# A change to a kernel

A Trainium2 kernel in raw Bass. Each change is traced through the code before it is run; then its result is given, and at the end why.

## The inputs

From the reference program:

~~~python
kernel_name = 'mk_flamingo_gated_d2_seqx_r8_79eb75'
~~~

The reference program's inputs, by name, type and shape:

~~~text
x: float32 [16, 128, 256]
ctx_2048: float32 [16, 128, 256]
g_xattn: float32 [2]
g_ffn: float32 [2]
L0_xattn_ssm_kernel: float32 [16, 256]
L0_xattn_D: float32 [16]
L0_ffn_w12: float32 [8, 256, 256]
L0_ffn_w3: float32 [8, 256, 128]
L0_ffn_router_w: float32 [8, 256]
L0_ffn_expert_bias: float32 [8]
L0_ffn_sw1: float32 [1024, 256]
L0_ffn_sw2: float32 [1024, 256]
L0_ffn_sw3: float32 [256, 1024]
L1_ffn_Wr: float32 [32, 256]
L1_ffn_br: float32 [32]
L1_ffn_W1: float32 [32, 128, 256]
L1_ffn_W2: float32 [32, 256, 128]
L1_ffn_Ws1: float32 [256, 256]
L1_ffn_Ws2: float32 [256, 256]
~~~

## The kernel

This version passes the check below. Parts that the changes do not touch are left out, as marked.

~~~python
from contextlib import ExitStack
import concourse.bass as bass
from concourse import mybir
F32 = mybir.dt.float32
F32R = mybir.dt.float32r
BF16 = mybir.dt.bfloat16
ALU = mybir.AluOpType
ACT = mybir.ActivationFunctionType
AX_X = mybir.AxisListType.X
P = 128
NB = 16
D = 256
T = NB * P
NH0, HD0 = 16, 8
NH1, HD1 = 16, 16
E0, E1 = 8, 32
U0 = 1024 // P + E0
U1 = E1 + 256 // P
TOP0, TOP1, G1, KG1 = 2, 6, 8, 4
SCALE1 = HD1 ** -0.5
ROUTE_SCALE = 2.5
BLK = 512
NBLK = T // BLK
BPB = BLK // P
EPS = 1e-5
FILL = -1.0e30
TAKEN = -2.0e30
S = 4
class Steps:
    def __init__(self, sem, start=0):
        self.sem, self.n = sem, start
    def up(self, ins, by=1):
        ins.then_inc(self.sem, by)
        self.n += by
        return self.n
def ap_of(view, offset, dims):
    return bass.AP(view.tensor, view.offset + offset, [list(view.ap[0])] + dims)
def build(nc, x, ctx_rev, ctx_rev_t, ctx_nat, ctx_nat_t, g_x, g_f, kpad, d_skip, wu0, rw0, eb0, wu1, rw1, br1,
          ident_c, anti_c, identb_c, rowmask_c, headmask_c, causal_c, out):
    top = ExitStack()
    with top:
        def sb(name, shape, dt=F32, ctx=top):
            return ctx.enter_context(nc.sbuf_tensor(name, shape, dt))
        def sem(name):
            return top.enter_context(nc.semaphore(name))
        bank = [top.enter_context(nc.psum_tensor(f"bank{i}", [P, 2, 512], F32)) for i in range(4)]
        def bk(i):
            return bank[i // 2][:, i % 2, :]
        X = sb("X", [P, NB, D])
        mv = sb("mv", [P, NB, 2])
        rstd = sb("rstd", [P, NB])
        ident = sb("ident", [P, P])
        tg = sb("tg", [P, 4])
        stats = sb("stats", [P, NB, 6])
        mhalf = sb("mhalf", [P, NB])
        vpe = sb("vpe", [P, NB])
# ... lines 57 to 68 left out
        def variances(dve, done, n, ready):
            for b in range(NB):
                last = dve.bn_aggr(mv[:, b, :], stats[:, b, :])
            last.then_inc(done, 1)
            dve.wait_ge(done, n + 1)
            dve.tensor_scalar(vpe[:], mv[:, :, 1], EPS, None, ALU.add).then_inc(ready, 1)
        def plain(eng):
            eng.sem_inc(s_held, 1)
        def rstd_part(phase):
            return sem(f"var_ready{phase}"), sem(f"rstd_ready{phase}")
        pa = ExitStack()
        with pa:
# ... lines 81 to 125 left out
            with nc.Block() as block:
                @block.sync
                def _(sp):
# ... lines 129 to 136 left out
                    for v in range(4):
                        src = bass.AP(kpad.tensor, kpad.offset + v * 384, [[1, P], [4 * 384, 4], [1, D]])
# ... lines 139 to 148 left out
                def _(pool):
# ... lines 150 to 170 left out
                def _(act):
# ... lines 172 to 190 left out
                    def operands(b, u, landed, has_next=True, values_landed=None):
# ... lines 192 to 206 left out
                        for blk in range(2):
                            dst = ap_of(VP[:, u, blk].rearrange("p a b -> p (a b)"), 0, [[P, 4], [40, 4], [1, 8]])
                            src = cRT[:, 1 - blk, bass.ds(b * P, P)].rearrange("p (g v i) -> p g v i", g=4, v=4)
# ... lines 210 to 235 left out
                def _(pe):
# ... lines 237 to 296 left out
                def _(dve):
                    dve.sem_inc(s_w, 2)
                    dve.sem_inc(s_xd, 2)
                    st = Steps(s_st)
# ... lines 301 to 314 left out
                    def decay(b, u, j):
# ... lines 316 to 320 left out
                        dve.tensor_tensor(W[:, j % 4, :, :], bank[j % 2][:, :, 0:384], TM[:, v, g:g + 2, :],
                                          ALU.mult).then_inc(s_w, 1)
                    def residual(b, u):
                        dve.wait_ge(s_a2, 4 * b + 12)
                        xb = X[:, bass.ds(b, 1), :].rearrange("p a d -> p (a d)")
                        dve.scalar_tensor_tensor(xb, acc_bank(u), tg[:, 0:1], xb, ALU.mult, ALU.add).then_inc(s_xd, 1)
                    def moments(b):
# ... lines 328 to 330 left out
                        dve.bn_stats(stats[:, bass.ds(b, 1), :].rearrange("p a d -> p (a d)"), xb).then_inc(s_sd, 1)
# ... lines 332 to 370 left out
        def feed_forward(tag, E, U, gated, rw, rbias, wu, gates, tgcol, route, final):
            WC = 768 if gated else 512
            HB = 2 if gated else 4
            LA = 1 if gated else 2
            WA = 2 if gated else 1
            YL = 0 if gated else 1
            NU = NBLK * U
            pf = ExitStack()
# ... lines 379 to 497 stand in the diff
                G = sb(f"G{tag}", [P, S, BLK], F32, pf)
                r = sb(f"r{tag}", [P, S, BLK], F32, pf)
                t = sb(f"t{tag}", [P, S, BLK], F32, pf)
                y = sb(f"y{tag}", [P, S, BLK], F32, pf)
                yhi = sb(f"yhi{tag}", [P, S, BLK], F32R, pf)
                ylo = sb(f"ylo{tag}", [P, S, BLK], F32R, pf)
                os_ = sb(f"os{tag}", [P, 2, BLK], F32, pf)
                s_wl = [sem(f"{tag}_w_loaded{i}") for i in range(S)]
                s_gl = [sem(f"{tag}_g_loaded{i}") for i in range(S)]
# ... lines 507 to 513 left out
                s_yl = sem(f"{tag}_y_lo")
                s_od = sem(f"{tag}_unit_out")
                s_os = sem(f"{tag}_out_scaled")
                s_ot = sem(f"{tag}_out_t")
                s_xa = sem(f"{tag}_x_added")
                s_xs = sem(f"{tag}_x_step")
# ... lines 520 to 559 stand in the diff
                                sp.dma_start(out.rearrange("(b p) d -> p b d", p=P)[:, blk * BPB:(blk + 1) * BPB, :],
                                             X[:, blk * BPB:(blk + 1) * BPB, :]).then_inc(s_fin, 16)
                            sp.wait_ge(s_fin, 16 * NBLK)
# ... lines 563 to 568 stand in the diff
                        def w_lo(blk, N, n, slot, landed):
                            pool.wait_ge(s_wh, N + 1)
                            pool.tensor_tensor(wlo[:, slot, :], wraw[:, slot, :], whi[:, slot, :].bitcast(F32),
                                               ALU.subtract).then_inc(s_wo, 1)
                        walk(pool, w_lo if gated else mult)
                    @block.scalar
                    def _(act):
                        def w_hi(N, slot, landed):
                            act.wait_ge(s_wl[slot], landed)
                            act.wait_ge(s_od, N + 1)
                            act.activation(whi[:, slot, :], wraw[:, slot, :], ACT.Copy).then_inc(s_wh, 1)
                        def y_hi(N, slot):
                            act.wait_ge(s_yd, N + S + 1)
                            act.wait_ge(s_od, N + 1)
                            act.activation(yhi[:, slot, :], y[:, slot, :], ACT.Copy).then_inc(s_yh, 1)
                        def hidden(N, slot, hb):
                            act.wait_ge(s_hd, N + 1)
                            act.wait_ge(s_yd, N + 1)
                            if gated:
                                act.activation(r[:, slot, :], bank[hb][:, 0, :], ACT.Silu).then_inc(s_ac, 1)
                            else:
                                act.activation(r[:, slot, :], bk(hb), ACT.Relu).then_inc(s_ac, 1)
                        def unit(blk, N, n, slot, landed):
                            def weights():
                                if not (is_int(N) and N + WA >= NU):
                                    w_hi(N + WA, (slot + WA) % S, landed + 16 * ((slot + WA) // S))
                            if not gated:
                                weights()
                            hidden(N, slot, slot % HB)
                            if gated:
                                weights()
                            if YL == 0:
                                y_hi(N, slot)
                            elif not (is_int(N) and N == 0):
                                y_hi(N - 1, (slot - 1) % S)
                        def epilogue(blk):
                            if YL == 1 and blk == NBLK - 1:
                                y_hi(NU - 1, (NU - 1) % S)
                            act.wait_ge(s_od, S + (blk + 1) * U)
                            if blk > 0:
                                act.wait_ge(s_ot, blk)
# ... lines 610 to 618 stand in the diff
                        dve.sem_inc(s_td, S)
                        dve.sem_inc(s_xa, 2)
                        def w_lo(N, slot):
                            dve.wait_ge(s_wh, N + 1)
                            dve.tensor_tensor(wlo[:, slot, :], wraw[:, slot, :], whi[:, slot, :].bitcast(F32),
                                              ALU.subtract).then_inc(s_wo, 1)
                        def y_lo(N, slot):
                            dve.wait_ge(s_yh, N + 1)
                            dve.tensor_tensor(ylo[:, slot, :], y[:, slot, :], yhi[:, slot, :].bitcast(F32),
                                              ALU.subtract).then_inc(s_yl, 1)
                        def unit(blk, N, n, slot, landed):
# ... lines 630 to 633 left out
                            if gated:
                                dve.tensor_tensor(t[:, slot, :], bank[slot % HB][:, 1, :], r[:, slot, :], ALU.mult).then_inc(s_td, 1)
                                dve.wait_ge(s_gl[slot], landed)
                                dve.wait_ge(s_td, N + S + 1)
                                dve.tensor_tensor(y[:, slot, :], t[:, slot, :], G[:, slot, :], ALU.mult).then_inc(s_yd, 1)
                            else:
                                dve.wait_ge(s_gl[slot], landed)
                                dve.tensor_tensor(t[:, slot, :], r[:, slot, :], G[:, slot, :], ALU.mult).then_inc(s_td, 1)
# ... lines 642 to 645 left out
                        def epilogue(blk):
                            if YL == 1 and blk == NBLK - 1:
                                y_lo(NU - 1, (NU - 1) % S)
                            dve.wait_ge(s_ot, blk + 1)
                            for i in range(2):
                                xv = X[:, blk * BPB + 2 * i:blk * BPB + 2 * i + 2, :].rearrange("p b d -> p (b d)")
                                last = dve.tensor_tensor(xv, acc(blk)[:, i, :], xv, ALU.add)
                            last.then_inc(s_xa, 1)
                            if not final:
# ... lines 655 to 663 stand in the diff
                        def h_prod(blk, N, slot):
                            pe.wait_ge(s_wo, S + N + 1)
                            if gated:
                                pe.wait_ge(s_td, N + S - HB + 1)
                            else:
                                pe.wait_ge(s_ac, N - HB + 1) if not (is_int(N) and N < HB) else None
# ... lines 670 to 677 left out
                                        m += 1
                            last.then_inc(s_hd, 1)
                        def o_prod(blk, N, n, slot):
                            pe.wait_ge(s_yl, N + 1)
                            first = is_int(n) and n == 0
# ... lines 683 to 688 stand in the diff
                                    last = pe.matmul(acc(blk)[:, c, :], w_[:, slot, wc], y_[:, slot, :],
                                                     start=(first and m == 0), stop=(end and m == 2), skip_group_check=True)
                            last.then_inc(s_od, 1)
                        def unit(blk, N, n, slot, landed):
                            if not (is_int(N) and N + LA >= NU):
                                nxt = blk + 1 if is_int(n) and n + LA >= U else blk
                                h_prod(nxt, N + LA, (slot + LA) % S)
                            o_prod(blk, N, n, slot)
                        def epilogue(blk):
                            pe.wait_ge(s_os, blk + 1)
                            for j in range(BPB):
                                for c in range(2):
# ... lines 701 to 785 stand in the diff
                step(dve.tensor_tensor(self.gm[:], self.gr[:, :, 0:G1], self.gd[:, :, 0:G1], ALU.not_equal))
                for k in range(E1 // G1):
                    last = dve.tensor_tensor(self.pd[:, :, 0:E1].rearrange("p b (g k) -> p b g k", k=E1 // G1)[:, :, :, k],
                                             q[:, :, :, k], self.gm[:], ALU.mult)
                step(last)
                top_k(dve, step, self.pd, self.rd, self.m8, E1, TOP1)
                step(dve.tensor_tensor(self.wt[:], self.rd[:, :, 0:E1], self.pd[:, :, 0:E1], ALU.not_equal))
                step(dve.tensor_tensor(self.wt[:], self.wt[:], self.sc[:], ALU.mult))
# ... lines 794 to 801 stand in the diff
            KT = sb("ctx_nat_t_sb", [P, 2, T], ctx=pc)
            headmask = sb("headmask", [P, 8], ctx=pc)
            causal = sb("causal", [P, 4, P], BF16, pc)
            identb = sb("identb", [P, P], BF16, pc)
            KP = sb("k_heads", [P, 2, 2, 8, P], ctx=pc)
            V = sb("v_slot", [P, 2, D + HD1], ctx=pc)
            xn = sb("xn_c", [P, 2, D], ctx=pc)
# ... lines 809 to 817 left out
            s_v, s_r = rstd_part("c")
            s_ag = sem("c_moments")
# ... lines 820 to 824 left out
            s_n = sem("c_normed")
# ... lines 826 to 846 left out
            with nc.Block() as block:
                @block.sync
                def _(sp):
                    sp.dma_start(headmask[:], headmask_c).then_inc(s_cc, 16)
                    sp.dma_start(causal[:], causal_c).then_inc(s_cc, 16)
                    sp.dma_start(identb[:], identb_c).then_inc(s_cc, 16)
                    for i in range(2):
                        ht = slice(T // 2 * i, T // 2 * (i + 1))
                        sp.dma_start(KT[:, :, ht], ctx_nat_t.rearrange("(c p) t -> p c t", p=P)[:, :, ht]).then_inc(s_cl[i], 16)
                    with sp.Fori(0, NB // 2) as i:
                        for u in range(2):
                            sp.wait_ge(s_pv, 8 * i + (4 * u + 4))
                            sp.dma_start(V[:, u, 0:D], ctx_nat[bass.ds(i * 2 * P + u * P, P), :]).then_inc(s_vl[u], 16)
                @block.gpsimd
                def _(pool):
                    pool.memset(V[:, :, D:D + HD1], 0.0).then_inc(s_vz, 1)
                    pool.wait_ge(s_v, 1)
                    pool.tensor_tensor(rstd[:], vpe[:], mhalf[:], ALU.pow).then_inc(s_r, 1)
                    def operands(b, u):
                        pool.wait_ge(s_s, 4 * b + 4)
                        for c in range(2):
                            last = pool.tensor_tensor(KP[:, u, c, :, :], KT[:, c, bass.ds(b * P, P)].unsqueeze(1).broadcast_to((P, 8, P)),
                                                      headmask[:].unsqueeze(2).broadcast_to((P, 8, P)), ALU.mult)
                        last.then_inc(s_kp, 1)
                    pool.wait_ge(s_cc, 48)
                    for i in range(2):
                        pool.wait_ge(s_cl[i], 16)
                        with pool.Fori(0, NB // 4) as j:
                            for u in range(2):
                                operands(8 * i + j * 2 + u, u)
                @block.tensor
                def _(pe):
# ... lines 879 to 952 left out
                def _(act):
# ... lines 954 to 974 left out
                def _(dve):
# ... lines 976 to 981 left out
                    def normed(b, u):
                        dve.wait_ge(s_xt, b + 1)
                        xb = X[:, bass.ds(b, 1), :].rearrange("p a d -> p (a d)")
                        dve.tensor_scalar(xn[:, u, :], xb, mv[:, bass.ds(b, 1), 0:1].rearrange("p a d -> p (a d)"),
                                          rstdq[:, bass.ds(b, 1)], ALU.subtract, ALU.mult).then_inc(s_n, 1)
# ... lines 987 to 1084 left out
~~~

## The check

Each version is built for the chip and then run in the instruction-level simulator with its race detector on. The run must end, and the outputs must be finite and agree with the reference within bounds. A version can fail by a data race, a semaphore race, a deadlock, NaN or inf, wrong values, a read of memory that it has not written, or a refusal by the build. The simulator fills memory that was never written with NaN and refuses most reads of bytes that still belong to an earlier tile. The race detector takes semaphore waits and drains, with what follows from them, as order. Queue order serves between TensorE's matmuls and transposes, except in the row-tile case below; on another engine it does not order a compute instruction's write after an earlier compute instruction's read, whatever the distance. It also counts as data races, when nothing orders them, two engines on one PSUM bank and 32-partition quadrant, reads included; two matmuls from different row tiles of one tiling mode into one bank and quadrant; and two Pool instructions in which different Q7 cores both read or both write the same 16 partitions, the cores being counted from each operand's start partition. A wait on an engine's compute instruction covers its earlier compute instructions. Most reads of SBUF or PSUM bytes last written under another tensor's name are refused, padding included.

## Change 1, to the kernel above

~~~diff
--- before.py
+++ after.py
@@ -379,119 +379,34 @@
             with pf:
                 xh = sb(f"xh{tag}", [P, 2, T], F32R, pf)
                 xl = sb(f"xl{tag}", [P, 2, T], F32R, pf)
-                pr = ExitStack()
-                with pr:
-                    xn = sb(f"xn{tag}", [P, BPB, D], F32, pr)
-                    rwf = sb(f"rwf{tag}", [P, 2, E], F32, pr)
-                    rwh = sb(f"rwh{tag}", [P, 2, E], F32R, pr)
-                    rwl = sb(f"rwl{tag}", [P, 2, E], F32R, pr)
-                    bias = sb(f"bias{tag}", [P, E], F32, pr)
-                    lts = sb(f"lts{tag}", [E, BLK], F32, pr)
-                    lg = sb(f"lg{tag}", [P, NB, E], F32, pr)
-                    gt = sb(f"gt{tag}", [P, NB, U], F32, pr)
-                    gts = sb(f"gts{tag}", [U, T], F32, pr)
-                    s_v, s_r = rstd_part(tag)
-                    s_ag = sem(f"{tag}_moments")
-                    s_rl = sem(f"{tag}_router_loaded")
-                    s_rw = sem(f"{tag}_router_split")
-                    s_n = sem(f"{tag}_normed")
-                    s_t = sem(f"{tag}_transposed")
-                    s_h = sem(f"{tag}_hi_ready")
-                    s_l = sem(f"{tag}_lo_ready")
-                    s_lt = sem(f"{tag}_logits_t")
-                    s_lc = sem(f"{tag}_logits_t_copied")
-                    s_lg = sem(f"{tag}_logits")
-                    s_lgc = sem(f"{tag}_logits_copied")
-                    s_sg = sem(f"{tag}_sigmoid")
-                    s_ro = sem(f"{tag}_route_step")
-                    s_gt = sem(f"{tag}_gates_ready")
-                    s_gT = sem(f"{tag}_gates_t")
-                    s_gc = sem(f"{tag}_gates_t_copied")
-                    s_gst = sem(f"{tag}_gates_stored")
-                    rt = route(pr, tag, lg, gt, bias, s_ro, s_sg)
-                    with nc.Block() as block:
-                        @block.sync
-                        def _(sp):
-                            sp.dma_start(rwf[:], rw.rearrange("(c p) e -> p c e", p=P)).then_inc(s_rl, 16)
-                            sp.dma_start(bias[:], rbias.partition_broadcast(P)).then_inc(s_rl, 16)
-                            sp.wait_ge(s_gc, 4)
-                            sp.dma_start(gates, gts[:]).then_inc(s_gst, 16)
-                            sp.wait_ge(s_gst, 16)
-                        @block.gpsimd
-                        def _(pool):
-                            pool.wait_ge(s_v, 1)
-                            pool.tensor_tensor(rstd[:], vpe[:], mhalf[:], ALU.pow).then_inc(s_r, 1)
-                        @block.tensor
-                        def _(pe):
-                            pe.sem_inc(s_t, 1)
-                            pe.wait_ge(s_rw, 4)
-                            with pe.Fori(0, NBLK) as k:
-                                pe.wait_ge(s_n, k + 1)
-                                pe.wait_ge(s_l, k + 1)
-                                for c in range(2):
-                                    for j in range(BPB):
-                                        last = pe.transpose(bk(c)[:, j * P:(j + 1) * P], xn[:, j, c * P:(c + 1) * P], ident[:])
-                                last.then_inc(s_t, 1)
-                                pe.wait_ge(s_h, k + 1)
-                                pe.wait_ge(s_l, k + 2)
-                                m = 0
-                                for c in range(2):
-                                    for w_, x_ in ((rwh, xh), (rwh, xl), (rwl, xh)):
-                                        last = pe.matmul(bk(2)[0:E, :], w_[:, c, :], x_[:, c, bass.ds(k * BLK, BLK)],
-                                                         start=(m == 0), stop=(m == 5))
-                                        m += 1
-                                last.then_inc(s_lt, 1)
-                                pe.wait_ge(s_lc, k + 1)
-                                pe.wait_ge(s_lgc, k + 1)
-                                plain(pe)
-                                for j in range(BPB):
-                                    last = pe.transpose(bk(3)[:, j * E:(j + 1) * E], lts[:, j * P:(j + 1) * P], ident[0:E, 0:E])
-                                last.then_inc(s_lg, 1)
-                            pe.wait_ge(s_gt, 1)
-                            for b in range(NB):
-                                last = pe.transpose(bk(4 + b // 4)[0:U, (b % 4) * P:(b % 4 + 1) * P], gt[:, b, :], ident[:])
-                                if b % 4 == 3:
-                                    last.then_inc(s_gT, 1)
-                        @block.scalar
-                        def _(act):
-                            act.wait_ge(s_rl, 32)
-                            act.activation(rwh[:].rearrange("p c e -> p (c e)"), rwf[:].rearrange("p c e -> p (c e)"), ACT.Copy).then_inc(s_rw, 1)
-                            with act.Fori(0, NBLK) as k:
-                                act.wait_ge(s_t, k + 2)
-                                for c in range(2):
-                                    last = act.activation(xh[:, c, bass.ds(k * BLK, BLK)], bk(c), ACT.Copy)
-                                last.then_inc(s_h, 1)
-                                act.wait_ge(s_lt, k + 1)
-                                act.activation(lts[:], bk(2)[0:E, :], ACT.Copy).then_inc(s_lc, 1)
-                            rt.scalar(act)
-                            for i in range(4):
-                                act.wait_ge(s_gT, i + 1)
-                                act.activation(gts[:, i * BLK:(i + 1) * BLK], bk(4 + i)[0:U, :], ACT.Copy).then_inc(s_gc, 1)
-                        @block.vector
-                        def _(dve):
-                            dve.sem_inc(s_l, 1)
-                            dve.sem_inc(s_lgc, 1)
-                            variances(dve, s_ag, 0, s_v)
-                            dve.wait_ge(s_rw, 1)
-                            dve.tensor_tensor(rwl[:], rwf[:], rwh[:].bitcast(F32), ALU.subtract).then_inc(s_rw, 3)
-                            dve.wait_ge(s_r, 1)
-                            with dve.Fori(0, NBLK) as k:
-                                dve.wait_ge(s_t, k + 1)
-                                for j in range(BPB):
-                                    last = dve.tensor_scalar(xn[:, j, :], X[:, bass.ds(k * BPB + j, 1), :].rearrange("p a d -> p (a d)"),
-                                                             mv[:, bass.ds(k * BPB + j, 1), 0:1].rearrange("p a d -> p (a d)"),
-                                                             rstd[:, bass.ds(k * BPB + j, 1)], ALU.subtract, ALU.mult)
-                                last.then_inc(s_n, 1)
-                                dve.wait_ge(s_h, k + 1)
-                                for c in range(2):
-                                    last = dve.tensor_tensor(xl[:, c, bass.ds(k * BLK, BLK)], bk(c),
-                                                             xh[:, c, bass.ds(k * BLK, BLK)].bitcast(F32), ALU.subtract)
-                                last.then_inc(s_l, 1)
-                                dve.wait_ge(s_lg, k + 1)
-                                dve.tensor_copy(lg[:, bass.ds(k * BPB, BPB), :].rearrange("p b e -> p (b e)"),
-                                                bk(3)[:, 0:BPB * E]).then_inc(s_lgc, 1)
-                            dve.wait_ge(s_lgc, NBLK + 1)
-                            rt.vector(dve, s_gt)
+                xn = sb(f"xn{tag}", [P, 2, BPB, D], F32, pf)
+                rwf = sb(f"rwf{tag}", [P, 2, E], F32, pf)
+                rwh = sb(f"rwh{tag}", [P, 2, E], F32R, pf)
+                rwl = sb(f"rwl{tag}", [P, 2, E], F32R, pf)
+                bias = sb(f"bias{tag}", [P, E], F32, pf)
+                lts = sb(f"lts{tag}", [E, BLK], F32, pf)
+                lg = sb(f"lg{tag}", [P, BPB, E], F32, pf)
+                gt = sb(f"gt{tag}", [P, BPB, U], F32, pf)
+                gts = sb(f"gts{tag}", [U, BLK], F32, pf)
+                s_v, s_r = rstd_part(tag)
+                s_ag = sem(f"{tag}_moments")
+                s_rl = sem(f"{tag}_router_loaded")
+                s_rw = sem(f"{tag}_router_split")
+                s_n = sem(f"{tag}_normed")
+                s_t = sem(f"{tag}_transposed")
+                s_h = sem(f"{tag}_hi_ready")
+                s_l = sem(f"{tag}_lo_ready")
+                s_lt = sem(f"{tag}_logits_t")
+                s_lc = sem(f"{tag}_logits_t_copied")
+                s_lg = sem(f"{tag}_logits")
+                s_lgc = sem(f"{tag}_logits_copied")
+                s_sg = sem(f"{tag}_sigmoid")
+                s_gt = sem(f"{tag}_gates_ready")
+                s_gT = sem(f"{tag}_gates_t")
+                s_gc = sem(f"{tag}_gates_t_copied")
+                s_gst = sem(f"{tag}_gates_stored")
+                s_ro = sem(f"{tag}_route_step")
+                rt = route(pf, lg, gt, bias, s_ro)
                 wraw = sb(f"wraw{tag}", [P, S, WC], F32, pf)
                 whi = sb(f"whi{tag}", [P, S, WC], F32R, pf)
                 wlo = sb(f"wlo{tag}", [P, S, WC], F32R, pf)
@@ -520,40 +435,60 @@
                 s_fin = sem(f"{tag}_stored")
                 def acc(blk):
                     return bank[2 + blk % 2]
+                TAIL = (U // S - 1) * S
+                def prep_banks(m):
+                    pair = bank[(2, 3, 3, 2)[m]]
+                    return pair[:, 0, :], pair[:, 1, :]
                 with nc.Block() as block:
                     def slot_value(blk, n, loop):
                         if loop is None:
                             return 16 * ((blk * U + n) // S + 1)
                         i, u = loop
                         return i * 16 + 16 * ((blk * U + u) // S + 1)
-                    def walk(eng, unit, epilogue=None, after=1):
+                    def walk(eng, unit, between=None):
                         for blk in range(NBLK):
                             base = blk * U
                             groups = U // S - 2
                             for n in range(S):
                                 unit(blk, base + n, n, (base + n) % S, slot_value(blk, n, None))
-                                if n == after and blk > 0 and epilogue:
-                                    epilogue(blk - 1)
+                                if between:
+                                    between(blk, n)
                             with eng.Fori(1, 1 + groups) as i:
                                 for u in range(S):
                                     unit(blk, i * S + (base + u), i * S + u, (base + u) % S, slot_value(blk, None, (i, u)))
-                            for n in range((1 + groups) * S, U):
+                            for n in range(TAIL, U):
                                 unit(blk, base + n, n, (base + n) % S, slot_value(blk, n, None))
-                        if epilogue:
-                            epilogue(NBLK - 1)
+                                if between:
+                                    between(blk, n)
                     def is_int(v):
                         return isinstance(v, int)
                     @block.sync
                     def _(sp):
-                        def unit(blk, N, n, slot, landed):
+                        def weights(N, n, slot):
                             sp.wait_ge(s_wo, N + 1)
                             src = wu[n] if is_int(n) else wu[bass.ds(n, 1), :, :].rearrange("a p c -> (a p) c")
                             sp.dma_start(wraw[:, slot, :], src).then_inc(s_wl[slot], 16)
+                        def store_gates(m):
+                            sp.wait_ge(s_gc, m + 1)
+                            sp.dma_start(gates[:, m * BLK:(m + 1) * BLK], gts[:]).then_inc(s_gst, 16)
+                        def unit(blk, N, n, slot, landed):
+                            if not (blk == 0 and is_int(n) and n < S):
+                                weights(N, n, slot)
+                            if is_int(n) and n == 0:
+                                sp.wait_ge(s_gst, 16 * (blk + 1))
                             sp.wait_ge(s_yd, N + 1)
                             cols = slice(blk * BLK, (blk + 1) * BLK)
                             row = gates[n:n + 1, cols] if is_int(n) else gates[bass.ds(n, 1), cols]
                             sp.dma_start(G[:, slot, :], row.rearrange("a t -> (a t)").partition_broadcast(P)).then_inc(s_gl[slot], 16)
-                        walk(sp, unit)
+                        def between(blk, n):
+                            if n == (TAIL if blk == 0 else S - 1) and blk < NBLK - 1:
+                                store_gates(blk + 1)
+                        sp.dma_start(rwf[:], rw.rearrange("(c p) e -> p c e", p=P)).then_inc(s_rl, 16)
+                        sp.dma_start(bias[:], rbias.partition_broadcast(P)).then_inc(s_rl, 16)
+                        for N in range(S):
+                            weights(N, N, N)
+                        store_gates(0)
+                        walk(sp, unit, between)
                         if final:
                             for blk in range(NBLK):
                                 sp.wait_ge(s_xa, blk + 3)
@@ -563,6 +498,8 @@
                     @block.gpsimd
                     def _(pool):
                         pool.sem_inc(s_wo if gated else s_yd, S)
+                        pool.wait_ge(s_v, 1)
+                        pool.tensor_tensor(rstd[:], vpe[:], mhalf[:], ALU.pow).then_inc(s_r, 1)
                         def mult(blk, N, n, slot, landed):
                             pool.wait_ge(s_td, N + S + 1)
                             pool.tensor_tensor(y[:, slot, :], t[:, slot, :], r[:, slot, :], ALU.mult).then_inc(s_yd, 1)
@@ -610,9 +547,53 @@
                             for c in range(2):
                                 last = act.activation(os_[:, c, :], acc(blk)[:, c, :], ACT.Copy, scale=tg[:, tgcol:tgcol + 1])
                             last.then_inc(s_os, 1)
+                        def x_hi(m):
+                            act.wait_ge(s_t, m + 1)
+                            for c in range(2):
+                                last = act.activation(xh[:, c, m * BLK:(m + 1) * BLK], prep_banks(m)[c], ACT.Copy)
+                            last.then_inc(s_h, 1)
+                        def logits_t_copy(m):
+                            act.wait_ge(s_lt, m + 1)
+                            if m > 0:
+                                act.wait_ge(s_lg, m)
+                            act.activation(lts[:], prep_banks(m)[0][0:E, :], ACT.Copy).then_inc(s_lc, 1)
+                        def sigmoid(m):
+                            act.wait_ge(s_lgc, m + 1)
+                            if m > 0:
+                                act.wait_ge(s_gt, m)
+                            act.activation(rt.sc[:], lg[:], ACT.Sigmoid).then_inc(s_sg, 1)
+                        def gates_t_copy(m):
+                            act.wait_ge(s_gT, m + 1)
+                            if m > 0:
+                                act.wait_ge(s_gst, 16 * m)
+                            act.activation(gts[:], prep_banks(m)[0][0:U, :], ACT.Copy).then_inc(s_gc, 1)
+                        def between(blk, n):
+                            if n == 1 and blk > 0:
+                                epilogue(blk - 1)
+                            if n == 2 and blk == 0:
+                                gates_t_copy(1)
+                            if blk + 2 < NBLK:
+                                if n == 3:
+                                    x_hi(blk + 2)
+                                if n == TAIL + 1:
+                                    logits_t_copy(blk + 2)
+                                if n == TAIL + 2:
+                                    sigmoid(blk + 2)
+                            if n == 0 and 0 < blk < NBLK - 1:
+                                gates_t_copy(blk + 1)
+                        act.wait_ge(s_rl, 32)
+                        act.activation(rwh[:].rearrange("p c e -> p (c e)"), rwf[:].rearrange("p c e -> p (c e)"), ACT.Copy).then_inc(s_rw, 1)
+                        x_hi(0)
+                        x_hi(1)
+                        logits_t_copy(0)
                         for N in range(WA):
                             w_hi(N, N, 16)
-                        walk(act, unit, epilogue)
+                        logits_t_copy(1)
+                        sigmoid(0)
+                        gates_t_copy(0)
+                        sigmoid(1)
+                        walk(act, unit, between)
+                        epilogue(NBLK - 1)
                     @block.vector
                     def _(dve):
                         dve.sem_inc(s_yd if gated else s_wo, S)
@@ -655,9 +636,60 @@
                                 dve.wait_ge(s_xa, blk + 3)
                                 for b in range(blk * BPB, (blk + 1) * BPB):
                                     dve.bn_stats(stats[:, b, :], X[:, b, :]).then_inc(s_xs, 1)
+                        def normed(m):
+                            if m > 1:
+                                dve.wait_ge(s_t, m - 1)
+                            for j in range(BPB):
+                                b = m * BPB + j
+                                last = dve.tensor_scalar(xn[:, m % 2, j, :], X[:, b, :], mv[:, b, 0:1], rstd[:, b:b + 1],
+                                                         ALU.subtract, ALU.mult)
+                            last.then_inc(s_n, 1)
+                        def x_lo(m):
+                            dve.wait_ge(s_h, m + 1)
+                            for c in range(2):
+                                tok = slice(m * BLK, (m + 1) * BLK)
+                                last = dve.tensor_tensor(xl[:, c, tok], prep_banks(m)[c], xh[:, c, tok].bitcast(F32), ALU.subtract)
+                            last.then_inc(s_l, 1)
+                        def logits(m):
+                            dve.wait_ge(s_lg, m + 1)
+                            if m > 0:
+                                dve.wait_ge(s_sg, m)
+                            rt.logits(dve, prep_banks(m)[1][:, 0:BPB * E].rearrange("p (b e) -> p b e", e=E), s_lgc)
+                        def gates_of(m):
+                            dve.wait_ge(s_sg, m + 1)
+                            if m > 0:
+                                dve.wait_ge(s_gT, m)
+                            rt.gates(dve, s_gt)
+                        def between(blk, n):
+                            if n == 0 and blk == 0:
+                                gates_of(1)
+                            if n == 2 and blk > 0:
+                                epilogue(blk - 1)
+                            if blk + 2 < NBLK:
+                                if n == 1:
+                                    normed(blk + 2)
+                                if n == 3:
+                                    x_lo(blk + 2)
+                                if n == TAIL + 2:
+                                    logits(blk + 2)
+                                if n == TAIL + 3:
+                                    gates_of(blk + 2)
+                        variances(dve, s_ag, 0, s_v)
+                        rt.constants(dve)
+                        dve.wait_ge(s_rw, 1)
+                        dve.tensor_tensor(rwl[:], rwf[:], rwh[:].bitcast(F32), ALU.subtract).then_inc(s_rw, 1)
+                        dve.wait_ge(s_r, 1)
+                        normed(0)
+                        normed(1)
+                        x_lo(0)
+                        x_lo(1)
                         for N in range(0 if gated else WA):
                             w_lo(N, N)
-                        walk(dve, unit, epilogue, 2)
+                        logits(0)
+                        gates_of(0)
+                        logits(1)
+                        walk(dve, unit, between)
+                        epilogue(NBLK - 1)
                     @block.tensor
                     def _(pe):
                         pe.sem_inc(s_od, S)
@@ -683,6 +715,7 @@
                             end = is_int(n) and n == U - 1
                             if first:
                                 pe.wait_ge(s_xa, blk + 1)
+                                pe.wait_ge(s_gc, (1, 3, 4, 4)[blk])
                             for c in range(2):
                                 wc = slice(WC - D + c * P, WC - D + (c + 1) * P)
                                 for m, (w_, y_) in enumerate(((whi, yhi), (whi, ylo), (wlo, yhi))):
@@ -701,85 +734,132 @@
                                     last = pe.transpose(acc(blk)[:, j // 2, (j % 2) * D + c * P:(j % 2) * D + (c + 1) * P],
                                                         os_[:, c, j * P:(j + 1) * P], ident[:])
                             last.then_inc(s_ot, 1)
+                        def transposed(m):
+                            pe.wait_ge(s_n, m + 1)
+                            if m == 2:
+                                pe.wait_ge(s_gc, 2)
+                            if m == 3:
+                                pe.wait_ge(s_xa, 3)
+                            for c in range(2):
+                                for j in range(BPB):
+                                    last = pe.transpose(prep_banks(m)[c][:, j * P:(j + 1) * P], xn[:, m % 2, j, c * P:(c + 1) * P], ident[:])
+                            last.then_inc(s_t, 1)
+                        def logits_t(m):
+                            pe.wait_ge(s_l, m + 1)
+                            tok = slice(m * BLK, (m + 1) * BLK)
+                            i = 0
+                            for c in range(2):
+                                for w_, x_ in ((rwh, xh), (rwh, xl), (rwl, xh)):
+                                    last = pe.matmul(prep_banks(m)[0][0:E, :], w_[:, c, :], x_[:, c, tok], start=(i == 0), stop=(i == 5))
+                                    i += 1
+                            last.then_inc(s_lt, 1)
+                        def logits(m):
+                            pe.wait_ge(s_lc, m + 1)
+                            for j in range(BPB):
+                                last = pe.transpose(prep_banks(m)[1][:, j * E:(j + 1) * E], lts[:, j * P:(j + 1) * P], ident[0:E, 0:E])
+                            last.then_inc(s_lg, 1)
+                        def gates_t(m):
+                            pe.wait_ge(s_gt, m + 1)
+                            for j in range(BPB):
+                                last = pe.transpose(prep_banks(m)[0][0:U, j * P:(j + 1) * P], gt[:, j, :], ident[:])
+                            last.then_inc(s_gT, 1)
+                        def between(blk, n):
+                            if n == 1 and blk > 0:
+                                epilogue(blk - 1)
+                            if n == 1 and blk == 0:
+                                gates_t(1)
+                            if blk + 2 < NBLK:
+                                if n == 2:
+                                    transposed(blk + 2)
+                                if n == TAIL:
+                                    logits_t(blk + 2)
+                                if n == TAIL + 1:
+                                    logits(blk + 2)
+                                if n == TAIL + 3:
+                                    gates_t(blk + 2)
+                        pe.wait_ge(s_rw, 2)
+                        for m in range(2):
+                            transposed(m)
+                        for m in range(2):
+                            logits_t(m)
+                            logits(m)
                         for N in range(LA):
                             h_prod(0, N, N)
-                        walk(pe, unit, epilogue)
+                        gates_t(0)
+                        walk(pe, unit, between)
+                        epilogue(NBLK - 1)
+        def top_k(dve, step, pd, rd, m8, n, k):
+            for b in range(BPB):
+                last = dve.max(m8[:, b, :], pd[:, b, 0:n])
+            step(last)
+            step(dve.memset(m8[:, :, k:8], FILL))
+            for b in range(BPB):
+                last = dve.match_replace(rd[:, b, :], m8[:, b, :], pd[:, b, :], TAKEN)
+            step(last)
         class Route0:
-            def __init__(self, ctx, tag, lg, gt, bias, s_ro, s_sg):
-                self.lg, self.gt, self.bias, self.s, self.s_sg = lg, gt, bias, s_ro, s_sg
-                self.sc = sb("sc0", [P, NB, E0], F32, ctx)
-                self.pd = sb("pd0", [P, NB, E0 + 6], F32, ctx)
-                self.rd = sb("rd0", [P, NB, E0 + 6], F32, ctx)
-                self.m8 = sb("m80", [P, NB, 8], F32, ctx)
-                self.wt = sb("wt0", [P, NB, E0], F32, ctx)
-                self.sm = sb("sm0", [P, NB], F32, ctx)
-                self.rc = sb("rc0", [P, NB], F32, ctx)
-            def scalar(self, act):
-                act.wait_ge(self.s, 1)
-                act.activation(self.sc[:], self.lg[:], ACT.Sigmoid).then_inc(self.s_sg, 1)
-            def vector(self, dve, s_gt):
-                st = Steps(self.s)
+            def __init__(self, ctx, lg, gt, bias, s_ro):
+                self.lg, self.gt, self.bias, self.st = lg, gt, bias, Steps(s_ro)
+                self.sc = sb("sc0", [P, BPB, E0], F32, ctx)
+                self.pd = sb("pd0", [P, BPB, E0 + 6], F32, ctx)
+                self.rd = sb("rd0", [P, BPB, E0 + 6], F32, ctx)
+                self.m8 = sb("m80", [P, BPB, 8], F32, ctx)
+                self.wt = sb("wt0", [P, BPB, E0], F32, ctx)
+                self.sm = sb("sm0", [P, BPB], F32, ctx)
+                self.rc = sb("rc0", [P, BPB], F32, ctx)
+            def constants(self, dve):
+                self.st.up(dve.memset(self.pd[:], FILL))
+                self.st.up(dve.memset(self.gt[:], 1.0))
+                dve.wait_ge(self.st.sem, self.st.n)
+            def logits(self, dve, src, ready):
+                dve.tensor_copy(self.lg[:], src).then_inc(ready, 1)
+            def gates(self, dve, ready):
                 def step(ins):
-                    dve.wait_ge(self.s, st.up(ins))
-                st.up(dve.memset(self.pd[:], FILL))
-                st.up(dve.memset(self.gt[:], 1.0))
-                dve.wait_ge(self.s, st.n)
-                dve.wait_ge(self.s_sg, 1)
-                step(dve.tensor_tensor(self.pd[:, :, 0:E0], self.sc[:], self.bias[:].unsqueeze(1).broadcast_to((P, NB, E0)), ALU.add))
+                    dve.wait_ge(self.st.sem, self.st.up(ins))
+                step(dve.tensor_tensor(self.pd[:, :, 0:E0], self.sc[:], self.bias[:].unsqueeze(1).broadcast_to((P, BPB, E0)), ALU.add))
                 top_k(dve, step, self.pd, self.rd, self.m8, E0, TOP0)
                 step(dve.tensor_tensor(self.wt[:], self.rd[:, :, 0:E0], self.pd[:, :, 0:E0], ALU.not_equal))
                 step(dve.tensor_tensor(self.wt[:], self.wt[:], self.sc[:], ALU.mult))
                 step(dve.tensor_reduce(self.sm[:], self.wt[:], AX_X, ALU.add))
                 step(dve.tensor_scalar(self.sm[:], self.sm[:], 1e-9, None, ALU.add))
                 step(dve.reciprocal(self.rc[:], self.sm[:]))
-                dve.tensor_tensor(self.gt[:, :, 0:E0], self.wt[:], self.rc[:].unsqueeze(2).broadcast_to((P, NB, E0)),
-                                  ALU.mult).then_inc(s_gt, 1)
-        def top_k(dve, step, pd, rd, m8, n, k):
-            for b in range(NB):
-                last = dve.max(m8[:, b, :], pd[:, b, 0:n])
-            step(last)
-            step(dve.memset(m8[:, :, k:8], FILL))
-            for b in range(NB):
-                last = dve.match_replace(rd[:, b, :], m8[:, b, :], pd[:, b, :], TAKEN)
-            step(last)
+                dve.tensor_tensor(self.gt[:, :, 0:E0], self.wt[:], self.rc[:].unsqueeze(2).broadcast_to((P, BPB, E0)),
+                                  ALU.mult).then_inc(ready, 1)
         class Route1:
-            def __init__(self, ctx, tag, lg, gt, bias, s_ro, s_sg):
-                self.lg, self.gt, self.bias, self.s, self.s_sg = lg, gt, bias, s_ro, s_sg
-                self.sc = sb("sc1", [P, NB, E1], F32, ctx)
-                self.hi = [sb(f"hi1{i}", [P, NB, G1], F32, ctx) for i in range(2)]
-                self.lo = [sb(f"lo1{i}", [P, NB, G1], F32, ctx) for i in range(2)]
-                self.gd = sb("gd1", [P, NB, G1 + 8 - KG1], F32, ctx)
-                self.gr = sb("gr1", [P, NB, G1 + 8 - KG1], F32, ctx)
-                self.gm = sb("gm1", [P, NB, G1], F32, ctx)
-                self.pd = sb("pd1", [P, NB, E1 + 8 - TOP1], F32, ctx)
-                self.rd = sb("rd1", [P, NB, E1 + 8 - TOP1], F32, ctx)
-                self.m8 = sb("m81", [P, NB, 8], F32, ctx)
-                self.wt = sb("wt1", [P, NB, E1], F32, ctx)
-                self.sm = sb("sm1", [P, NB], F32, ctx)
-                self.rc = sb("rc1", [P, NB], F32, ctx)
-            def scalar(self, act):
-                act.wait_ge(self.s, 1)
-                act.activation(self.sc[:], self.lg[:], ACT.Sigmoid).then_inc(self.s_sg, 1)
-            def vector(self, dve, s_gt):
-                st = Steps(self.s)
+            def __init__(self, ctx, lg, gt, bias, s_ro):
+                self.lg, self.gt, self.bias, self.st = lg, gt, bias, Steps(s_ro)
+                self.sc = sb("sc1", [P, BPB, E1], F32, ctx)
+                self.hi = [sb(f"hi1{i}", [P, BPB, G1], F32, ctx) for i in range(2)]
+                self.lo = [sb(f"lo1{i}", [P, BPB, G1], F32, ctx) for i in range(2)]
+                self.gd = sb("gd1", [P, BPB, G1 + 8 - KG1], F32, ctx)
+                self.gr = sb("gr1", [P, BPB, G1 + 8 - KG1], F32, ctx)
+                self.gm = sb("gm1", [P, BPB, G1], F32, ctx)
+                self.pd = sb("pd1", [P, BPB, E1 + 8 - TOP1], F32, ctx)
+                self.rd = sb("rd1", [P, BPB, E1 + 8 - TOP1], F32, ctx)
+                self.m8 = sb("m81", [P, BPB, 8], F32, ctx)
+                self.wt = sb("wt1", [P, BPB, E1], F32, ctx)
+                self.sm = sb("sm1", [P, BPB], F32, ctx)
+                self.rc = sb("rc1", [P, BPB], F32, ctx)
+            def constants(self, dve):
+                self.st.up(dve.memset(self.pd[:], FILL))
+                self.st.up(dve.memset(self.gd[:], FILL))
+                self.st.up(dve.memset(self.gt[:], 1.0))
+                dve.wait_ge(self.st.sem, self.st.n)
+            def logits(self, dve, src, ready):
+                dve.tensor_tensor(self.lg[:], src, self.bias[:].unsqueeze(1).broadcast_to((P, BPB, E1)), ALU.add).then_inc(ready, 1)
+            def gates(self, dve, ready):
+                st = self.st
                 def step(ins):
-                    dve.wait_ge(self.s, st.up(ins))
-                step(dve.tensor_tensor(self.lg[:], self.lg[:], self.bias[:].unsqueeze(1).broadcast_to((P, NB, E1)), ALU.add))
-                st.up(dve.memset(self.pd[:], FILL))
-                st.up(dve.memset(self.gd[:], FILL))
-                st.up(dve.memset(self.gt[:], 1.0))
-                dve.wait_ge(self.s, st.n)
-                dve.wait_ge(self.s_sg, 1)
+                    dve.wait_ge(st.sem, st.up(ins))
                 q = self.sc[:].rearrange("p b (g k) -> p b g k", k=E1 // G1)
                 for i in range(2):
                     a, c = q[:, :, :, 2 * i], q[:, :, :, 2 * i + 1]
                     st.up(dve.tensor_tensor(self.hi[i][:], a, c, ALU.max))
                     st.up(dve.tensor_tensor(self.lo[i][:], a, c, ALU.min))
-                dve.wait_ge(self.s, st.n)
+                dve.wait_ge(st.sem, st.n)
                 for i in range(2):
                     st.up(dve.tensor_tensor(self.lo[i][:], self.lo[i][:], self.hi[i][:], ALU.add))
                 st.up(dve.tensor_tensor(self.gm[:], self.hi[0][:], self.hi[1][:], ALU.add))
-                dve.wait_ge(self.s, st.n)
+                dve.wait_ge(st.sem, st.n)
                 step(dve.tensor_tensor(self.lo[0][:], self.lo[0][:], self.lo[1][:], ALU.max))
                 step(dve.tensor_tensor(self.gd[:, :, 0:G1], self.lo[0][:], self.gm[:], ALU.max))
                 top_k(dve, step, self.gd, self.gr, self.m8, G1, KG1)
@@ -794,8 +874,8 @@
                 step(dve.tensor_reduce(self.sm[:], self.wt[:], AX_X, ALU.add))
                 step(dve.tensor_scalar(self.sm[:], self.sm[:], 1e-20, None, ALU.add))
                 step(dve.reciprocal(self.rc[:], self.sm[:]))
-                step(dve.tensor_tensor(self.wt[:], self.wt[:], self.rc[:].unsqueeze(2).broadcast_to((P, NB, E1)), ALU.mult))
-                dve.tensor_scalar(self.gt[:, :, 0:E1], self.wt[:], ROUTE_SCALE, None, ALU.mult).then_inc(s_gt, 1)
+                step(dve.tensor_tensor(self.wt[:], self.wt[:], self.rc[:].unsqueeze(2).broadcast_to((P, BPB, E1)), ALU.mult))
+                dve.tensor_scalar(self.gt[:, :, 0:E1], self.wt[:], ROUTE_SCALE, None, ALU.mult).then_inc(ready, 1)
         feed_forward("f0", E0, U0, True, rw0, eb0, wu0, gates0, 2, Route0, False)
         pc = ExitStack()
         with pc:
~~~

### Trace

**Step 1. Hunks in order.**
- Hunk 1 removes the separate routing block. Its buffers (`xn` now [P,2,BPB,D]; `lg`, `gt`, `gts` cut to one block) move into `pf`.
- Hunk 2 adds `TAIL`, `prep_banks` and `between`. The sync queue now loads weights 0..3 early and stores gates per block (`s_gst`, `s_gc`).
- Hunk 3 puts the `pow` on Pool ahead of its walk.
- Hunk 4 adds `x_hi`, `logits_t_copy`, `sigmoid` and `gates_t_copy` to ScalarE, with a new prologue.
- Hunk 5 adds `normed`, `x_lo`, `logits` and `gates_of` to VectorE.
- Hunk 6 makes `o_prod` wait on `s_gc`.
- Hunk 7 adds the PE helpers and a new prologue. The Route classes shrink to BPB and keep one `Steps` counter.
- Hunk 8 is the matching tail of Route1.

**Step 2. Space.** The buffers used to be freed before `wraw`. For a gated pass, `X` is 16 KiB, `xh`+`xl` 32, `xn` 8, the three weight buffers 36, the six unit buffers 48, `os_` 4, and router pieces under 10. That is about 155 KiB plus small tensors, against about 208 usable. There is room.

**Step 3. PSUM banks.** `acc(blk)` is bank 2,3,2,3 and `prep_banks(m)` is bank 2,3,3,2. Does block 2's preparation meet block 1's sums in bank 3? `pe.wait_ge(s_gc, (1, 3, 4, 4)[blk])` asks 3 before block 1 accumulates, so gates 2 have been copied. Preparation 3 takes bank 2 in block 1. `pe.wait_ge(s_xa, 3)` is met by two initial counts plus epilogue 0. Inside one preparation, ScalarE reads, then VectorE (`s_h`), then PE writes (`s_l`), then ScalarE (`s_lt`), PE (`s_lc`), VectorE (`s_lg`). Two engines never share the bank unordered.

**Step 4. Single buffers reused.** `lts` is rewritten after `act.wait_ge(s_lg, m)`, `lg` after `s_sg` ≥ m, `sc` after `s_gt` ≥ m, `gt` after `s_gT` ≥ m, `gts` after `s_gst` ≥ 16·m. `xn[m % 2]` is rewritten for m=2 after `s_t` ≥ 1. The last gates instruction reads `wt` and increments only `s_gt`; the next round's first `step` wait covers it before `wt` is rewritten. All are ordered.

**Step 5. DMA counts on `s_gst`.** Could two stores be in flight on it? Store 0 precedes the walk, and unit 0 of block 0 waits 16. Store 1 is at n = TAIL, and block 1's unit 0 waits 32. Store 2 follows at n = 3, and block 2 waits 48. Each store is waited for before the next is issued. The Trainium skill warns that two DMAs sharing a semaphore can satisfy a wait early; that overlap does not arise here.

**Step 6. Prologue, gated pass (f0): LA=1, WA=2.** PE runs `transposed` 0,1, `logits_t`/`logits` 0,1, `h_prod(0,0)`, then `gates_t(0)`. `h_prod(0,0)` waits `s_wo` ≥ 5. Pool's `w_lo` gives the fifth after `s_wh` ≥ 1, and ScalarE issued `w_hi(0)` and `w_hi(1)` right after `logits_t_copy(0)`. `s_td` ≥ 3 is met by the initial 4. So PE reaches `gates_t(0)`, and its `s_gt` ≥ 1 comes from `gates_of(0)` after `sigmoid(0)`. ScalarE's `gates_t_copy(0)` then passes.

**Step 7. Gated walk.** PE at n=2 needs `s_gc` 2, which ScalarE gives after unit 2; its `hidden` needs `s_hd` 3 from `h_prod(2)`, issued in PE's unit 1. At n=13, PE's `logits(2)` needs `s_lc` 3 from ScalarE after unit 13, whose `h_prod(13)` came in PE's unit 12. At block 1, `o_prod` needs `s_gc` 3, given after ScalarE's unit 16, whose product was issued before `gates_t(2)`. No cycle appears; lines 630 to 633 and 642 to 645 are left out.

**Step 8. Prologue, ungated pass: LA=2, WA=1.** The call for f1 is left out, but `LA`, `WA` and every `else` arm are written for an ungated pass, and f0 is the gated one. Real numbers:
- `s_wo` starts at 4 from `dve.sem_inc(s_yd if gated else s_wo, S)`.
- ScalarE's `for N in range(WA): w_hi(N, N, 16)` issues only `w_hi(0)`, so `s_wh` = 1.
- VectorE's `for N in range(0 if gated else WA): w_lo(N, N)` issues only `w_lo(0)`, so `s_wo` = 5.
- PE's `for N in range(LA): h_prod(0, N, N)` issues N=0 (needs 5, passes), then N=1, with `pe.wait_ge(s_wo, S + N + 1)` = 6.

Who gives the sixth? `w_lo(1)`, which waits `s_wh` ≥ 2. That increment comes only from `w_hi(1)`, issued by `weights()` in ScalarE's walk at unit 0 (N + WA = 1).

**Step 9. Can ScalarE reach its walk?** Before it stand `logits_t_copy(1)`, `sigmoid(0)`, `gates_t_copy(0)`, `sigmoid(1)`. The first two pass: PE issued `logits_t(1)` and `logits(0)`, and VectorE issued `logits(0)`. Then `gates_t_copy(0)` does `act.wait_ge(s_gT, m + 1)`, needing 1. The only source of `s_gT` is PE's `gates_t`, and `gates_t(0)` stands after the `h_prod` loop. So PE waits for `s_wo` 6, that for `s_wh` 2, that for ScalarE past `s_gT` 1, and that for PE past `s_wo` 6. The ring closes.

**Step 10. Could anything break it?** Pool increments `s_yd` and runs `mult` when ungated, so it adds nothing to `s_wo`. The left-out VectorE unit lines can issue `w_lo(1)` but not supply `s_wh`. In the old code nothing stood between `w_hi(0)` and ScalarE's walk, so `w_hi(1)` followed at once.

**Step 11. Remaining places.** `s_rw` now counts 1 then 1, and PE waits 2, consistent. `Steps` advances only outside `Fori`, so its constants hold. For U=34, TAIL is 28, matching (1 + 6)·4.

**Step 12. Weighing.** The first feed-forward should run through. The ungated one should stop on every schedule, with PE on `s_wo` ≥ 6 and ScalarE on `s_gT` ≥ 1, before any output is stored. No earlier race or wrong value was found, so a deadlock is forecast. What remains uncertain is the unseen f1 call.

Verdict before the run: it deadlocks (chance of passing: 4 in 100).

### Result

The version deadlocked.

~~~text
DeadlockException: Deadlock detected!
simulate(): machine quiescent with 43 timeline(s) still parked — deadlock:
  core 0 I-5953: parked on SemWait { wait: SyncWait { sync_type: semaphore, id: 221, ant_name: Some("f1_gates_t_copied"), wait_mode: sem_ge_imm, wait_value: Some(1), wait_reg: None }, receive_overhead_ns: 0 }
  core 0 I-6433: parked on SemWait { wait: SyncWait { sync_type: semaphore, id: 236, ant_name: Some("f1_t_done"), wait_mode: sem_ge_imm, wait_value: Some(5), wait_reg: None }, receive_overhead_ns: 35 }
  core 0 I-6633: parked on SemWait { wait: SyncWait { sync_type: semaphore, id: 220, ant_name: Some("f1_gates_t"), wait_mode: sem_ge_imm, wait_value: Some(1), wait_reg: None }, receive_overhead_ns: 8 }
  core 0 I-7412: parked on SemWait { wait: SyncWait { sync_type: semaphore, id: 232, ant_name: Some("f1_w_hi"), wait_mode: sem_ge_imm, wait_value: Some(2), wait_reg: None }, receive_overhead_ns: 7 }
  core 0 I-8224: parked on SemWait { wait: SyncWait { sync_type: semaphore, id: 233, ant_name: Some("f1_w_lo"), wait_mode: sem_ge_imm, wait_value: Some(6), wait_reg: None }, receive_overhead_ns: 29 }
[cut]
~~~

## Trying a fix

Steps 8 and 9 found this ring. In the message, the TensorE wait is f1_w_lo at 6, VectorE's w_lo(1) waits for f1_w_hi at 2, ScalarE waits for f1_gates_t at 1, and the sync queue's store_gates(0) waits for f1_gates_t_copied at 1. gates_t(0) must precede h_prod of unit 1.

~~~diff
--- before.py
+++ after.py
@@ -786,5 +786,6 @@
                         for N in range(LA):
                             h_prod(0, N, N)
-                        gates_t(0)
+                            if N == 0:
+                                gates_t(0)
                         walk(pe, unit, between)
                         epilogue(NBLK - 1)
~~~

Unit 0's product needs only `s_wo` 5, so `gates_t(0)` now runs and ScalarE can reach `w_hi(1)`, which frees the sixth count. VectorE's parked wait shows that it already stands at `w_lo(1)`. With `LA` = 1 the order of f0 is unchanged, and no count, bank or buffer is added. The printed waits of the f1 walk trace through without a ring. A later race or deadlock, hidden by this stop or resting on left-out lines, remains the risk. Chance of passing: 85 in 100.

The patched version passed the check.

The run confirms that issuing `gates_t(0)` right after unit 0's product removes the ring, and the check found no second fault behind it; the patched version was not run on a chip. The patch cures the fault. Only the ungated order changes: unit 1's product now stands behind the first gate transposes, and f0 keeps its order.

## Why change 1 failed

A wait can be met only if no increment that it needs stands, directly or through other queues, behind that wait itself. Here the sixth count of `s_wo` stood behind `w_hi(1)`, that behind `gates_t_copy(0)`, that behind `gates_t(0)`, and that behind the wait for the sixth count. In the starting kernel the same `h_prod` loop stood, but no gate copy stood between `w_hi(0)` and ScalarE's walk, so `w_hi(1)` followed at once. A chip would hang too (not run): the Trainium skill's page on debugging hangs lists unsatisfiable semaphore waits as a cause.

The trace in hindsight. Steps 8 and 9 decided it, and the parked waits match them. Step 8 took f1 as ungated although its call is left out; the names and counts in the message settle that. Step 7 left open the omitted VectorE unit lines; the run stopped in f1, so f0 ran through. Steps 2 to 5 and 11 named no second fault, and the pass of the patched version agrees with that in the simulator.

To carry over. When a change adds work with cross-engine waits to a prologue shared by two configurations, count each look-ahead product's semaphore for both settings (here `LA` 2 with `WA` 1). Check that no increment it needs lies behind a wait on work queued after it.
